# A change to a kernel

A Trainium2 kernel in raw Bass. Each change is traced through the code before it is run; then its result is given, and at the end why.

## The inputs

From the reference program:

~~~python
kernel_name = 'mk_seq_postln_d2_jaxref_r8_1ad02a'
~~~

The reference program's inputs, by name, type and shape:

~~~text
L0_attn_x: float32 [4, 512, 256]
L0_attn_Wq: float32 [256, 256]
L0_attn_Wk: float32 [256, 256]
L0_attn_Wv: float32 [256, 256]
L0_attn_Wo: float32 [256, 256]
L0_attn_Wb: float32 [256, 16]
L0_ffn_amp_w: float32 [256, 256]
L0_ffn_amp_b: float32 [256]
L0_ffn_ph_w: float32 [256, 256]
L0_ffn_ph_b: float32 [256]
L0_ffn_ent_w: float32 [2, 256, 1024]
L0_ffn_ent_b: float32 [2, 1024]
L0_ffn_ent_pw: float32 [2, 1024, 256]
L0_ffn_ent_pb: float32 [2, 256]
L0_ffn_path_w: float32 [2, 2, 256, 256]
L0_ffn_path_b: float32 [2, 2, 256]
L0_ffn_phase: float32 [2, 2, 256]
L0_ffn_ln3_g: float32 [2, 256]
L0_ffn_ln3_b: float32 [2, 256]
L0_ffn_ln4_g: float32 [2, 256]
L0_ffn_ln4_b: float32 [2, 256]
L1_attn_c_attn_w: float32 [288, 256]
L1_attn_c_attn_b: float32 [288]
L1_attn_c_proj_w: float32 [256, 256]
L1_attn_c_proj_b: float32 [256]
L1_ffn_Wg: float32 [256, 8]
L1_ffn_W: float32 [8, 256, 256]
L1_ffn_b: float32 [8, 256]
~~~

## The kernel

This version passes the check below. Parts that the changes do not touch are left out, as marked.

~~~python
# ... lines 1 to 3 stand in the diff
from concourse import mybir
ALU = mybir.AluOpType
ACT = mybir.ActivationFunctionType
# ... lines 7 to 12 stand in the diff
KD = D // P
R = 32
NT = N // R
G4 = 4
NG = NT // G4
# ... lines 18 to 21 left out
SLOT = 32
NGRP = B * HG
E = 8
PI = float(np.pi)
# ... lines 26 to 30 left out
    def sem(name):
        held.append(nc.alloc_semaphore(prefix + name))
        return held[-1]
    return sem
def bcast(ap, dims):
    return bass.AP(tensor=ap.tensor, offset=ap.offset, ap=[list(ap.ap[0])] + [list(d) for d in dims])
def rows_bcast(dram, offset, n):
    return bass.AP(tensor=dram.tensor, offset=dram.offset + offset, ap=[[0, P], [1, n]])
def heads_stored(eng, g, i):
    eng.wait_ge(g.q_st[i], 16 * NG // 2)
    eng.wait_ge(g.k_st[i], 16 * 4 * NG // 2)
def phase_qkv(nc, g):
    with ExitStack() as ctx:
        sb = lambda n, s, d=F32: ctx.enter_context(nc.sbuf_tensor(n, s, d))
        sem = semaphores(nc, ctx, "")
        WC = 3 * D + H
        w = sb("l0_wqkvb", [P, KD, WC])
        xT = sb("l0_xT", [P, G4, KD, P])
# ... lines 49 to 55 left out
        ld_x, ld_w, ld_i, ld_c = [sem(f"x_loaded{q}") for q in range(NG)], sem("w_loaded"), sem("identity_loaded"), sem("rope_loaded")
# ... lines 57 to 62 left out
        ps = g.ps
# ... lines 64 to 70 left out
        def _(sp):
            def load_x(q):
                for b in range(B):
                    sp.dma_start(g.X[R * b:R * b + R, G4 * q:G4 * q + G4, :], x_d[b, P * q:P * q + P].rearrange("(c i) d -> i c d", i=R)).then_inc(ld_x[q], 16)
            sp.dma_start(g.idf[:, :], g.ident_d).then_inc(ld_i, 16)
            load_x(0)
            load_x(1)
            sp.dma_start(cosT[:, :, :], g.cos_d).then_inc(ld_c, 16)
            sp.dma_start(sinT[:, :, :], g.sin_d).then_inc(ld_c, 16)
            load_x(2)
            load_x(3)
            for q in range(NG):
                if q == LAST:
                    sp.wait_ge(beta_ok, 2 * NG)
# ... lines 85 to 91 left out
        def _(act):
# ... lines 93 to 95 left out
            def transposed(c):
# ... lines 97 to 99 left out
                nc.scalar.copy(xT[:, c % G4, :, :], ps[:, c % 2, 0:KD * P].rearrange("p (k m) -> p k m", k=KD)).then_inc(xT_sb, 1)
            def rows(c):
# ... lines 102 to 104 left out
                nc.scalar.copy(qk[:, c % 8, :], ps[:, 2 + c % 2, :]).then_inc(qk_sb, 1)
            def k_operands(c):
                q, o = c // G4, c % G4 * R
                act.wait_ge(kT_ps, c + 1)
                nc.scalar.copy(g.KT[:, :, c, :], ps[:, 6, :].rearrange("p (g m) -> p g m", g=HG)).then_inc(kk_sb, 1)
                if q >= 2 and c % G4 == 0:
                    act.wait_ge(g.k_st[q % 2], 16 * 4 * (q // 2))
                nc.scalar.copy(QKT[q % 2][:, 4:8, :, o:o + R], ps[:, 6, :].rearrange("p (x b i) -> p x b i", x=4, b=B)).then_inc(kk_sb, 1)
            def exp(q):
                be = g.beta[:, q * G4:(q + 1) * G4, :]
                act.wait_ge(v_sb, (q + 1) * G4)
                nc.scalar.activation(be, be, ACT.Exp, scale=-1.0).then_inc(bexp, 1)
# ... lines 117 to 120 left out
            def k_rows(q):
                act.wait_ge(kn_ok, q + 1)
                nc.scalar.copy(g.VK[:, q * G4:(q + 1) * G4, :, HD:2 * HD], g.KBP[:, q * G4:(q + 1) * G4, :, 0:HD]).then_inc(kr_ok, 1)
# ... lines 124 to 159 left out
        def _(dve):
# ... lines 161 to 188 left out
            def beta_steps(q):
                be = g.beta[:, q * G4:(q + 1) * G4, :]
# ... lines 191 to 287 left out
def phase_delta(nc, g):
    ps = g.ps
    UW = g.KT
    NV, NB2 = 4, 2 * NT
    with ExitStack() as both:
        sb = lambda n, s, d=F32: both.enter_context(nc.sbuf_tensor(n, s, d))
        VA = g.VK[:, :, :, :].rearrange("p c h e -> p (c h e)")[:, 0:NV * 2 * N].rearrange("p (v f j q b e) -> p v f j q b e", v=NV, f=2, j=4, q=2, b=B)
        VC = sb("v_new_and_ones", [P, 2, H, 2 * HD])
        IS = sb("eye_and_state", [P, 2, 2, B, HD])
# ... lines 297 to 299 left out
def delta_blocks(nc, g, ps, UW, VC, IS, eye, own):
    with ExitStack() as ctx:
        sb = lambda n, s, d=F32: ctx.enter_context(nc.sbuf_tensor(n, s, d))
        sem = semaphores(nc, ctx, "")
# ... lines 304 to 478 left out
def delta_scan(nc, g, ps, UW, VA, VC, IS, eye, own, NV, NB2):
    with ExitStack() as ctx:
        sem = semaphores(nc, ctx, "")
        mask_ld, ones_ok = sem("mask_loaded"), sem("ones_rows")
        g.maskq = g.forever.enter_context(nc.sbuf_tensor("mask_q_rows", [P, N], F32, side="right"))
        g.QS, g.KS = (g.ring.enter_context(nc.sbuf_tensor(n, [P, g.NS, HG, N], F32, side="right")) for n in ("q_heads", "kb_heads"))
# ... lines 485 to 509 left out
        def _(dve):
            def state(s, f):
# ... lines 512 to 514 left out
                st = IS[:, f, :, :, :].rearrange("p q b e -> p (q b e)")
# ... lines 516 to 591 left out
def phase_attention(nc, g, name, OT, QT, KT, streamed, max_row, va):
    with ExitStack() as ctx:
        sb = lambda n, s, d=F32: ctx.enter_context(nc.sbuf_tensor(f"{name}_{n}", s, d))
        sem = semaphores(nc, ctx, f"{name}_")
        ps = g.ps
# ... lines 597 to 600 left out
        zero_ok, row_ps, row_ok = sem("max_rows_zeroed"), sem("score_rows_psum"), sem("row_unit_done")
# ... lines 602 to 617 left out
        def _(pe):
# ... lines 619 to 662 left out
            pe.wait_ge(zero_ok, 1)
# ... lines 664 to 680 left out
        def _(dve):
            nc.vector.memset(mx[:, :, :, :], 0.0).then_inc(zero_ok, 1)
            dve.wait_ge(zero_ok, 1)
            for n, (G, u) in enumerate(ROW_ORDER):
                b, gq = G // HG, G % HG
                dve.wait_ge(row_ps, n + 1)
                if u < UNITS:
# ... lines 688 to 694 left out
                    last.then_inc(row_ok, 1)
                else:
                    if G >= 2:
                        dve.wait_ge(e_ps, 2 * UNITS * (G - 1))
                    nc.vector.tensor_tensor(QM[:, G % 2, :], QT(b, gq), ps[:, row_bank(G, UNITS, 0), :], ALU.add).then_inc(row_ok, 1)
        @block.scalar
        def _(act):
            def out_group(G):
                b, gq = G // HG, G % HG
                act.wait_ge(pv_ok, G + 1)
                nc.scalar.copy(OT[:, gq, :, R * b:R * b + R], ps[:, PV_BANK, :].rearrange("p (c i) -> p c i", c=NT)).then_inc(ot_sb, 1)
# ... lines 706 to 726 left out
class LayerNorm:
    def __init__(self, nc, ctx, name, eps):
        self.nc = nc
        sb = lambda n, s: ctx.enter_context(nc.sbuf_tensor(f"{name}_{n}", s, F32))
        sem = semaphores(nc, ctx, f"{name}_")
        self.eps = eps
        self.st, self.mv, self.sd, self.rs = sb("stats", [P, 4, 6]), sb("mean_var", [P, 4, 2]), sb("std", [P, 4, 1]), sb("rstd", [P, 4, 1])
        self.nm, self.nm_ok = sb("neg_mean_rstd", [P, 4, 1]), sem("neg_mean_rstd_ok")
        self.st_ok, self.mv_ok, self.sd_ok, self.rs_ok, self.y_ok = sem("stats_ok"), sem("mean_var_ok"), sem("std_ok"), sem("rstd_ok"), sem("normalized")
    def stats(self, dve, n, x):
        nc, s = self.nc, n % 4
        if n >= 4:
            dve.wait_ge(self.y_ok, n - 3)
        nc.vector.bn_stats(self.st[:, s, :], x).then_inc(self.st_ok, 1)
    def mean_var(self, dve, n):
        dve.wait_ge(self.st_ok, n + 1)
        self.nc.vector.bn_aggr(self.mv[:, n % 4, :], self.st[:, n % 4, :]).then_inc(self.mv_ok, 1)
    def std(self, act, n):
        act.wait_ge(self.mv_ok, n + 1)
        if n >= 4:
            act.wait_ge(self.rs_ok, n - 3)
        self.nc.scalar.activation(self.sd[:, n % 4, :], self.mv[:, n % 4, 1:2], ACT.Sqrt, bias=self.eps).then_inc(self.sd_ok, 1)
    def rstd(self, dve, n):
        dve.wait_ge(self.sd_ok, n + 1)
        self.nc.vector.reciprocal(self.rs[:, n % 4, :], self.sd[:, n % 4, :]).then_inc(self.rs_ok, 1)
    def shift(self, dve, n):
        s = n % 4
        dve.wait_ge(self.rs_ok, n + 1)
        self.nc.vector.scalar_tensor_tensor(out=self.nm[:, s, :], in0=self.mv[:, s, 0:1], scalar=-1.0, in1=self.rs[:, s, :],
                                            op0=ALU.mult, op1=ALU.mult).then_inc(self.nm_ok, 1)
    def apply_act(self, act, n, out, x):
        s = n % 4
        act.wait_ge(self.nm_ok, n + 1)
        self.nc.scalar.activation(out, x, ACT.Identity, scale=self.rs[:, s, :], bias=self.nm[:, s, :]).then_inc(self.y_ok, 1)
    def apply(self, dve, n, out, x):
        s = n % 4
        dve.wait_ge(self.rs_ok, n + 1)
        self.nc.vector.tensor_scalar(out, x, self.mv[:, s, 0:1], self.rs[:, s, :], ALU.subtract, ALU.mult).then_inc(self.y_ok, 1)
def phase_out_proj(nc, g, OT):
    with ExitStack() as ctx:
        sb = lambda n, s, d=F32: ctx.enter_context(nc.sbuf_tensor(f"l1p_{n}", s, d))
        sem = semaphores(nc, ctx, "l1p_")
        ps = g.ps
        W, bias = g.cpT, g.cpb
# ... lines 771 to 776 stand in the diff
        LAG = 7
# ... lines 778 to 787 stand in the diff
                if c >= 2:
                    pe.wait_ge(on_ok, c - 1)
                for q in range(HG):
                    last = nc.tensor.transpose(ps[:, c % 2, q * P:(q + 1) * P], OT[:, q, c, :], g.idf[:, :])
                last.then_inc(o_ps, 1)
            def headsT(c):
                pe.wait_ge(on_ok, c + 1)
                if c >= 2:
                    pe.wait_ge(t_sb, c - 1)
                for k in range(KD):
                    last = nc.tensor.transpose(ps[:, 2 + c % 2, k * P:(k + 1) * P], on[:, c % 2, k * P:(k + 1) * P], g.idf[:, :])
                last.then_inc(t_ps, 1)
            def project(c):
                pe.wait_ge(t_sb, c + 1)
                if c >= 2:
                    pe.wait_ge(u_ok, c - 1)
                for k in range(KD):
                    last = nc.tensor.matmul(ps[:, 4 + c % 2, 0:D], onT[:, c % 2, k, :], W[:, k, :], start=(k == 0), stop=(k == KD - 1))
                last.then_inc(y_ps, 1)
            def xpose(c):
                pe.wait_ge(ln.y_ok, c + 1)
# ... lines 809 to 815 stand in the diff
                    pe.wait_ge(gate_ld, 16)
                pe.wait_ge(x_sb, c + 1)
                for k in range(KD):
                    last = nc.tensor.matmul(ps[:, 7, c * E:(c + 1) * E], g.xTm[:, c, k, :], g.Wg[:, k, :], start=(k == 0), stop=(k == KD - 1))
# ... lines 820 to 822 left out
            for c in range(NT + LAG):
# ... lines 824 to 831 left out
                if c > LAG:
                    logits(c - LAG - 1)
            logits(NT - 1)
        @block.vector
        def _(dve):
            def heads(c):
                dve.wait_ge(o_ps, c + 1)
                if c >= 2:
                    dve.wait_ge(t_ps, c - 1)
                v = ps[:, c % 2, :].rearrange("p (h e) -> p h e", h=H)
                nc.vector.reciprocal(rec[:, c % 2, :], v[:, :, HD]).then_inc(rec_ok, 1)
                dve.wait_ge(rec_ok, c + 1)
                nc.vector.tensor_tensor(on[:, c % 2, :].rearrange("p (h e) -> p h e", h=H), v[:, :, 0:HD],
                                        bcast(rec[:, c % 2, :], [[1, H], [0, HD]]), ALU.mult).then_inc(on_ok, 1)
            def residual(c):
                dve.wait_ge(y_ps, c + 1)
                dve.wait_ge(b_ok, c + 1)
                nc.vector.tensor_tensor(g.X[:, c, :], g.X[:, c, :], ps[:, 4 + c % 2, 0:D], ALU.add).then_inc(u_ok, 1)
            for c in range(NT + 4):
                if c < NT:
                    heads(c)
                if 4 <= c:
                    ln.rstd(dve, c - 4)
                if 2 <= c < NT + 2:
                    residual(c - 2)
                if 4 <= c:
                    ln.shift(dve, c - 4)
                if 2 <= c < NT + 2:
                    dve.wait_ge(u_ok, c - 1)
                    ln.stats(dve, c - 2, g.X[:, c - 2, :])
                    ln.mean_var(dve, c - 2)
        @block.scalar
        def _(act):
            for c in range(NT + LAG):
                if c < NT:
                    act.wait_ge(t_ps, c + 1)
                    if c >= 2:
                        act.wait_ge(y_ps, c - 1)
                    nc.scalar.copy(onT[:, c % 2, :, :], ps[:, 2 + c % 2, 0:KD * P].rearrange("p (k m) -> p k m", k=KD)).then_inc(t_sb, 1)
# ... lines 871 to 877 stand in the diff
        @block.gpsimd
# ... lines 879 to 884 stand in the diff
        for q in range(2):
            sp.dma_start(g.pw[:, l, q, :, :], d["L0_ffn_path_w"][l, q].rearrange("(k p) n -> p k n", p=P)).then_inc(g.path_ld, 16)
    sp.dma_start(g.Wap[:, :, 0:D], d["L0_ffn_amp_w"].rearrange("(k p) n -> p k n", p=P)).then_inc(g.ffn_ld, 16)
    sp.dma_start(g.Wap[:, :, D:], d["L0_ffn_ph_w"].rearrange("(k p) n -> p k n", p=P)).then_inc(g.ffn_ld, 16)
    sp.dma_start(g.bap[:, 0:D], rows_bcast(d["L0_ffn_amp_b"], 0, D)).then_inc(g.ffn_ld, 16)
    sp.dma_start(g.bap[:, D:], rows_bcast(d["L0_ffn_ph_b"], 0, D)).then_inc(g.ffn_ld, 16)
    for x, n in enumerate(("ln4_g", "ln4_b")):
        sp.dma_start(g.gb_last[:, x, :], rows_bcast(d["L0_ffn_" + n], D, D)).then_inc(g.ffn_ld, 16)
VECS = [("phase", 8), ("path_b", 8), ("ent_b", 16), ("ln3_g", 4), ("ln4_g", 4), ("ln3_b", 4), ("ln4_b", 4), ("ent_pb", 4)]
VEC0 = {n: sum(w for _, w in VECS[:i]) for i, (n, _) in enumerate(VECS)}
NVEC = sum(w for _, w in VECS)
def load_early_ffn_weights(sp, g):
    d = g.d
    for n, w in VECS:
        v = d["L0_ffn_" + n]
        sp.dma_start(g.vec_rows[VEC0[n]:VEC0[n] + w, :], bass.AP(tensor=v.tensor, offset=v.offset, ap=[[P, w], [1, P]])).then_inc(g.early_ld, 16)
# ... lines 901 to 908 left out
def phase_proj_weights(nc, g, OT):
    KF = 4 * D // P
    with ExitStack() as ctx:
        sb = lambda n, s, d=F32: ctx.enter_context(nc.sbuf_tensor(f"l0p_{n}", s, d))
        sem = semaphores(nc, ctx, "l0p_")
        ps = g.ps
        W = sb("wo", [P, KD, D])
        rec, on, onT = sb("inv_sum", [P, 2, H]), sb("heads", [P, 2, D]), sb("headsT", [P, 2, KD, P])
# ... lines 917 to 926 left out
        o_ps, rec_ok, on_ok, t_ps, t_sb, y_ps, u_ok = (sem("rows_psum"), sem("inv_sum_ok"), sem("heads_ok"), sem("headsT_psum"), sem("headsT_sbuf"), sem("proj_psum"), sem("residual_added"))
        wo_ld, w_ps, w_free, mod_st, sin_ok, path_st, fold_st = (sem("wo_loaded"), sem("weight_step_psum"), [sem(f"weight_bank_read{i}") for i in range(2)], sem("modulation"),
                                                               sem("sines"), sem("path_weights"), sem("folded"))
        mean_st, slot_ok, quad_st, const_ok = sem("weight_means"), sem("bias_slots"), sem("quadratics"), sem("constants")
        ln = LayerNorm(nc, ctx, "l0p", g.eps[:, 0:1])
# ... lines 932 to 947 left out
        def _(pe):
# ... lines 949 to 954 left out
            def project(c):
                if c == 0:
                    pe.wait_ge(wo_ld, 16)
                pe.wait_ge(t_sb, c + 1)
                if c >= 2:
                    pe.wait_ge(u_ok, c - 1)
                for k in range(KD):
                    last = nc.tensor.matmul(ps[:, 4 + c % 2, 0:D], onT[:, c % 2, k, :], W[:, k, :], start=(k == 0), stop=(k == KD - 1))
                last.then_inc(y_ps, 1)
            def tile(c):
                if c + 1 < NT:
                    rows(c + 1)
                pe.wait_ge(on_ok, c + 1)
                if c >= 2:
                    pe.wait_ge(t_sb, c - 1)
                for k in range(KD):
                    last = nc.tensor.transpose(ps[:, 2 + c % 2, k * P:(k + 1) * P], on[:, c % 2, k * P:(k + 1) * P], g.idf[:, :])
                last.then_inc(t_ps, 1)
                if c:
                    project(c - 1)
# ... lines 975 to 978 left out
            def columns():
                pe.wait_ge(g.early_ld, 16 * EARLY_LOADS)
                nc.tensor.transpose(bank("cols")[:, 0:NVEC], g.vec_rows[0:NVEC, :], g.idf[0:NVEC, 0:NVEC]).then_inc(w_ps, 1)
# ... lines 982 to 993 left out
            def ent_product(l, m):
# ... lines 995 to 999 left out
                nc.tensor.matmul(o[:, m * P:(m + 1) * P], g.idf[:, :], g.idf[:, :], start=False, stop=True).then_inc(w_ps, 1)
# ... lines 1001 to 1127 left out
        def _(dve):
# ... lines 1129 to 1136 left out
            def tile(c):
                if 4 <= c:
                    ln.rstd(dve, c - 4)
                if 2 <= c < NT + 2:
                    dve.wait_ge(y_ps, c - 1)
                    nc.vector.tensor_tensor(g.X[:, c - 2, :], g.X[:, c - 2, :], ps[:, 4 + c % 2, 0:D], ALU.add).then_inc(u_ok, 1)
                if c < NT:
                    heads(c)
                if 4 <= c:
                    ln.shift(dve, c - 4)
                if 2 <= c < NT + 2:
                    dve.wait_ge(u_ok, c - 1)
                    ln.stats(dve, c - 2, g.X[:, c - 2, :])
                    ln.mean_var(dve, c - 2)
# ... lines 1151 to 1157 left out
            def step(ins):
                n[0] += 1
                ins.then_inc(mod_st, 1)
                dve.wait_ge(mod_st, n[0])
# ... lines 1162 to 1227 left out
            def slots():
# ... lines 1229 to 1281 left out
            def tile(c):
                if c < NT:
                    act.wait_ge(t_ps, c + 1)
                    if c >= 2:
                        act.wait_ge(y_ps, c - 1)
                    nc.scalar.copy(onT[:, c % 2, :, :], ps[:, 2 + c % 2, 0:KD * P].rearrange("p (k m) -> p k m", k=KD)).then_inc(t_sb, 1)
                if 3 <= c < NT + 3:
                    ln.std(act, c - 3)
                if 5 <= c:
                    ln.apply_act(act, c - 5, g.X[:, c - 5, :], g.X[:, c - 5, :])
# ... lines 1292 to 1374 left out
def phase_ffn(nc, g):
    with ExitStack() as ctx:
        sb = lambda n, s, d=F32: ctx.enter_context(nc.sbuf_tensor(f"ffn_{n}", s, d))
        sem = semaphores(nc, ctx, f"ffn_")
        ps = g.ps
# ... lines 1380 to 1382 left out
        xT = sb("xT", [P, 4, KD, P])
# ... lines 1384 to 1387 left out
        t_ps, t_sb, z_ps, z_ok, sg_ok, ar_ok, sn_ok, h0_ok, c_ok = (sem("T_psum"), sem("T_sbuf"), sem("z_psum"), sem("z_rows"), sem("sigmoid_tanh"),
                                                                  sem("sine_args"), sem("sines"), sem("h0_rows"), sem("const"))
        m_ps, sq_ok, ie_ok, ch_ok, sr_ok = sem("products_psum"), sem("squares_summed"), sem("inner_products_sbuf"), [sem(f"deviation_sums{q}") for q in range(NG)], sem("deviation_roots")
        y_ps, y_sq, s4_ok, r4_ok, hz_ok, xb_ok, fx_ok = (sem("y_psum"), sem("y_squares"), sem("std4_ok"), sem("rstd4_ok"), sem("h_rows"), sem("x_plus_beta"), sem("x_plus_h"))
        ln = LayerNorm(nc, ctx, "ffnln", g.eps[:, 0:1])
# ... lines 1393 to 1598 left out
        def _(dve):
# ... lines 1600 to 1625 left out
                def step(ins):
                    n[0] += 1
                    ins.then_inc(ch_ok[q], 1)
                    if n[0] not in (1, 5, 13, 14):
                        dve.wait_ge(ch_ok[q], n[0])
# ... lines 1631 to 1653 left out
            def last_rows(c):
                dve.wait_ge(s4_ok, c + 1)
                nc.vector.reciprocal(rs[:, c:c + 1], sd[:, c:c + 1]).then_inc(r4_ok, 1)
# ... lines 1657 to 1660 left out
                nc.vector.tensor_tensor(g.X[:, c, :], g.X[:, c, :], U[:, c, :], ALU.add).then_inc(fx_ok, 1)
# ... lines 1662 to 1664 left out
            def shift(c):
                ln.rstd(dve, c)
                ln.shift(dve, c)
# ... lines 1668 to 1696 left out
        def _(pool):
            for c in range(NT):
                pool.wait_ge(t_ps, T_AT["x", c] + 1)
                nc.gpsimd.tensor_tensor(g.X[:, c, :], g.X[:, c, :], g.gb_last[:, 1, :], ALU.add).then_inc(xb_ok, 1)
            pool.wait_ge(h0_ok, NG)
            nc.gpsimd.memset(g.wq[:, :, :, :, :], 0.0).then_inc(w_pad, 1)
V_ROW = HD + 1
def load_l1_qkv(sp, g):
# ... lines 1705 to 1710 left out
    cb = d["L1_attn_c_attn_b"]
    sp.dma_start(g.qk_bias[:, :], g.slot_one_d).then_inc(g.l1_ld, 16)
    sp.wait_ge(g.l1_ld, 16 * 5)
    for j in range(4):
        for x in range(HG + 1):
            o = HD * (4 * x + j) if x < HG else D
            sp.dma_start(g.qk_bias[SLOT * j:SLOT * j + HD, x:x + 1], bass.AP(tensor=cb.tensor, offset=o, ap=[[1, HD], [1, 1]])).then_inc(g.l1_ld, 16)
    for s in range(2):
        r = SLOT * s + V_ROW
        sp.dma_start(g.qk_bias[r:r + HD // 2, HG:HG + 1], bass.AP(tensor=cb.tensor, offset=D + HD + HD // 2 * s, ap=[[1, HD // 2], [1, 1]])).then_inc(g.l1_ld, 16)
    sp.dma_start(g.cpb[:, :], rows_bcast(d["L1_attn_c_proj_b"], 0, D)).then_inc(g.l1_ld, 16)
L1_LOADS = 5 + 4 * (HG + 1) + 3
def phase_l1_qkv(nc, g):
    with ExitStack() as ctx:
        sem = semaphores(nc, ctx, f"l1q_")
        ps = g.ps
        q_ps, q_sb, v_ps, v_ok, one = sem("qT_psum"), sem("qT_sbuf"), sem("v_psum"), sem("v_ok"), sem("ones")
# ... lines 1728 to 1730 left out
        def _(pe):
# ... lines 1732 to 1738 left out
            for u, (b, x) in enumerate(UNIT):
# ... lines 1740 to 1747 left out
        def _(act):
            for u, (b, x) in enumerate(UNIT):
                act.wait_ge(q_ps, u + 1)
                dst = g.QT1[:, x, b, :] if x < HG else g.KT1[:, b, :]
                nc.scalar.activation(dst, ps[:, 4 + u % 2, :], ACT.Identity, bias=g.qk_bias[:, x:x + 1]).then_inc(q_sb, 1)
        @block.vector
        def _(dve):
            nc.vector.memset(g.VA1[:, :, HD:2 * HD], 1.0).then_inc(one, 1)
            for b in range(B):
# ... lines 1757 to 1884 stand in the diff
        g.ps = ctx.enter_context(nc.psum_tensor("psum", [P, 8, 512], F32))
        g.out_stored = ctx.enter_context(nc.semaphore("output_stored"))
        g.X = sb("x_rows", [P, NT, D])
        g.idf = sb("identity", [P, P])
        g.forever = ctx
        g.eps = sb("epsilons", [P, 2])
        g.NS = 2
        g.q_st, g.k_st = ([ctx.enter_context(nc.semaphore(f"{n}_heads_stored{i}")) for i in range(2)] for n in ("q", "k"))
        g.beta_st = ctx.enter_context(nc.semaphore("beta_stored"))
        g.heads_ld = [ctx.enter_context(nc.semaphore(f"heads_loaded{i}")) for i in range(B)]
# ... lines 1895 to 1898 left out
        with ExitStack() as c2:
            sb2 = lambda n, s, d=F32: c2.enter_context(nc.sbuf_tensor(n, s, d))
# ... lines 1901 to 1919 left out
        g.l1_ld, g.ffn_ld, g.path_ld, g.early_ld = (ctx.enter_context(nc.semaphore(n)) for n in ("l1_params_loaded", "ffn_params_loaded", "path_weights_loaded", "ent_weights_loaded"))
        with ExitStack() as c2:
            sb2 = lambda n, s, d=F32: c2.enter_context(nc.sbuf_tensor(n, s, d))
# ... lines 1923 to 1930 left out
            with ExitStack() as raw:
                g.pw = raw.enter_context(nc.sbuf_tensor("path_w", [P, 2, 2, KD, D], F32))
                phase_proj_weights(nc, g, OT)
            if upto <= 3:
                return
# ... lines 1936 to 1942 stand in the diff
            sb2 = lambda n, s, d=F32: c2.enter_context(nc.sbuf_tensor(n, s, d))
            OT = sb2("l1_heads_out", [P, HG, NT, P])
            with ExitStack() as c3:
                g.QT1 = c3.enter_context(nc.sbuf_tensor("l1_q_heads", [P, HG, B, N], F32, side="right"))
# ... lines 1947 to 1952 stand in the diff
        phase_moe(nc, g)
def consts():
    low = np.float32(-3e38)
    q, k = np.arange(P)[:, None], np.arange(P)[None, :]
    slot = np.arange(P)[:, None] % SLOT
    col, own = np.arange(HD)[None, :], np.arange(2 * B * HD)[None, :]
    inv = (1.0 / (np.float32(10000.0) ** (np.arange(0, HD, 2, dtype=np.float32) / np.float32(HD)))).astype(np.float32)
    th = (np.arange(N, dtype=np.float32)[:, None] * inv).astype(np.float32)
    cos, sin = np.cos(th), np.sin(th)
    lay = lambda a: np.ascontiguousarray(np.tile(a.reshape(NT, R, HD).transpose(1, 0, 2), (B, 1, 1)), dtype=np.float32)
    return {
        "ident": np.eye(P, dtype=np.float32),
# ... lines 1965 to 1970 stand in the diff
    }
_INS = ["L0_attn_x", "L0_attn_Wq", "L0_attn_Wk", "L0_attn_Wv", "L0_attn_Wo", "L0_attn_Wb", "L0_ffn_amp_w", "L0_ffn_amp_b",
        "L0_ffn_ph_w", "L0_ffn_ph_b", "L0_ffn_ent_w", "L0_ffn_ent_b", "L0_ffn_ent_pw", "L0_ffn_ent_pb", "L0_ffn_path_w",
        "L0_ffn_path_b", "L0_ffn_phase", "L0_ffn_ln3_g", "L0_ffn_ln3_b", "L0_ffn_ln4_g", "L0_ffn_ln4_b",
        "L1_attn_c_attn_w", "L1_attn_c_attn_b", "L1_attn_c_proj_w", "L1_attn_c_proj_b", "L1_ffn_Wg", "L1_ffn_W", "L1_ffn_b"]
def build(nc, arrays, upto=99):
    g = Ctx()
# ... lines 1978 to 1989 stand in the diff
    from concourse.bass_utils import run_bass_kernel_spmd as _run
    nc = _bacc.Bacc("TRN2", target_bir_lowering=False, num_devices=1)
    arrays = {n: np.ascontiguousarray(inputs[n]) for n in _INS}
    arrays.update(consts())
# ... lines 1994 to 1996 left out
~~~

## The check

Each version is built for the chip and then run in the instruction-level simulator with its race detector on. The run must end, and the outputs must be finite and agree with the reference within bounds. A version can fail by a data race, a semaphore race, a deadlock, NaN or inf, wrong values, a read of memory that it has not written, or a refusal by the build. The simulator fills memory that was never written with NaN and refuses most reads of bytes that still belong to an earlier tile.

## Change 1, to the kernel above

~~~diff
--- before.py
+++ after.py
@@ -1,3 +1,4 @@
+import itertools
 from contextlib import ExitStack
 import numpy as np
 import concourse.bass as bass
@@ -7,6 +8,7 @@
 AX = mybir.AxisListType
 F32 = mybir.dt.float32
 BF16 = mybir.dt.bfloat16
+I32 = mybir.dt.int32
 P = 128
 B, N, D, H = 4, 512, 256, 16
 HD = D // H
@@ -771,6 +773,7 @@
         rec, on, onT = sb("inv_sum", [P, 2, H]), sb("heads", [P, 2, D]), sb("headsT", [P, 2, KD, P])
         o_ps, rec_ok, on_ok, t_ps, t_sb, y_ps, u_ok, b_ok = (sem("rows_psum"), sem("inv_sum_ok"), sem("heads_ok"), sem("headsT_psum"), sem("headsT_sbuf"),
                                                            sem("proj_psum"), sem("residual_added"), sem("bias_added"))
+        zero, zero_ok = sb("zeros", [P, ZW]), sem("zeros_ok")
         gate_ld, x_ps, x_sb = sem("gate_loaded"), sem("xT_psum"), sem("xT_sbuf")
         ln = LayerNorm(nc, ctx, "l1p", g.eps[:, 0:1])
         block = ctx.enter_context(nc.Block())
@@ -778,10 +781,15 @@
         @block.sync
         def _(sp):
             sp.dma_start(g.Wg[:, :, :], g.d["L1_ffn_Wg"].rearrange("(k p) n -> p k n", p=P)).then_inc(gate_ld, 16)
-            sp.dma_start(g.be[:, :], g.d["L1_ffn_b"]).then_inc(g.we_ld, 16)
+            sp.dma_start(g.route[:, :], g.route_d).then_inc(g.route_ld, 16)
+            sp.dma_start(g.be[:, :, :], bass.AP(tensor=g.d["L1_ffn_b"].tensor, offset=g.d["L1_ffn_b"].offset, ap=[[E * D, 1], [1, E * D]])).then_inc(g.we_ld, 16)
             for e in range(E):
                 sp.dma_start(g.We[:, :, e, :], g.d["L1_ffn_W"][e].rearrange("(k p) n -> p k n", p=P)).then_inc(g.we_ld, 16)
+            sp.wait_ge(zero_ok, 1)
+            for i in range(NZERO):
+                sp.dma_start(bass.AP(tensor=g.sorted_d.tensor, offset=g.sorted_d.offset + i * P * ZW, ap=[[ZW, P], [1, ZW]]), zero[:, :]).then_inc(g.zero_st, 16)
             sp.wait_ge(gate_ld, 16)
+            sp.wait_ge(g.zero_st, 16 * NZERO)
         @block.tensor
         def _(pe):
             def rows(c):
@@ -809,7 +817,7 @@
                 if c:
                     pe.wait_ge(x_sb, c)
                 for k in range(KD):
-                    last = nc.tensor.transpose(ps[:, 6, k * P:(k + 1) * P], g.X[:, c, k * P:(k + 1) * P], g.idf[:, :])
+                    last = nc.tensor.transpose(ps[:, 6, k * P:(k + 1) * P], g.XR[:, c, k * P:(k + 1) * P], g.idf[:, :])
                 last.then_inc(x_ps, 1)
             def logits(c):
                 if c == 0:
@@ -871,7 +879,7 @@
                 if 3 <= c < NT + 3:
                     ln.std(act, c - 3)
                 if 5 <= c < NT + 5:
-                    ln.apply_act(act, c - 5, g.X[:, c - 5, :], g.X[:, c - 5, :])
+                    ln.apply_act(act, c - 5, g.XR[:, c - 5, 0:D], g.X[:, c - 5, :])
                 if c >= LAG:
                     act.wait_ge(x_ps, c - LAG + 1)
                     nc.scalar.copy(g.xTm[:, c - LAG, :, :], ps[:, 6, 0:KD * P].rearrange("p (k m) -> p k m", k=KD)).then_inc(x_sb, 1)
@@ -879,6 +887,8 @@
         def _(pool):
             for c in range(NT):
                 nc.gpsimd.tensor_tensor(g.X[:, c, :], g.X[:, c, :], bias[:, :], ALU.add).then_inc(b_ok, 1)
+                if c == 3:
+                    nc.gpsimd.memset(zero[:, :], 0.0).then_inc(zero_ok, 1)
 def load_ffn_weights(sp, g):
     d = g.d
     for l in range(2):
@@ -1757,128 +1767,168 @@
                 dve.wait_ge(v_ps, b + 1)
                 src = ps[:, 6 + b % 2, :].rearrange("p (t s e) -> p t s e", t=4, s=4)[:, :, 0:2, V_ROW:V_ROW + HD // 2]
                 nc.vector.tensor_copy(g.VA1[:, 4 * b:4 * b + 4, 0:HD].rearrange("p t (s e) -> p t s e", s=2), src).then_inc(v_ok, 1)
+NTS = NT + E - 1
+XW = D + 2
+LOADS = [(t, 1) for t in range(4)] + [(t, 2) for t in range(4, 12, 2)] + [(12, 4), (16, 4), (20, 3)]
+NZERO = 6
+ZW = NTS * XW // NZERO
+ROUTE = list(itertools.accumulate((0, NT, E * E, NTS, NT, P)))
 def phase_moe(nc, g):
     with ExitStack() as ctx:
         sb = lambda n, s, d=F32: ctx.enter_context(nc.sbuf_tensor(f"moe_{n}", s, d))
         sem = semaphores(nc, ctx, f"moe_")
         ps = g.ps
-        We, Wg, be = g.We, g.Wg, g.be
-        xT = g.xTm
-        lg, pr, rk, cb = sb("logits", [P, NT, E]), sb("exps", [P, NT, E]), sb("rank", [P, NT, E]), sb("combine", [P, NT, E])
-        mxl, sm, first = sb("neg_max", [P, NT]), sb("inv_sum", [P, NT]), sb("first_rank", [P, NT])
-        cT = sb("combineT", [E, NT, P])
-        order = sb("order", [P, E])
-        NB = 4
-        acc = sb("acc", [P, NB, D])
-        or_ok, gt, ex_ok, cb_ok, ct_ps, ct_sb, b_ps, y_ps, a_ok = (
-            sem("order_ok"), sem("gate_steps"), sem("exps_ok"), sem("combine_ok"),
-            sem("combineT_psum"), sem("combineT_sbuf"), sem("bias_psum"), sem("expert_psum"), sem("accumulated"))
-        st = g.out_stored
+        We, be, XR, rt = g.We, g.be, g.XR, g.route
+        lim, below, tile_no, row_no, before = (rt[:, ROUTE[i]:ROUTE[i + 1]] for i in range(5))
+        lg, pr, oh = sb("logits", [P, NT, E]), sb("exps", [P, NT, E]), sb("choice", [P, NT, E])
+        mxl, sm, first = sb("max", [P, NT]), sb("sum", [P, NT]), sb("first_rank", [P, NT])
+        cs, cm, tl, tm, st, en = (sb("tile_choices", [P, E]), sb("over_limit", [P, E, NT]), sb("tiles", [P, E]), sb("tiles_below", [P, E, E]), sb("first_tile", [P, E]), sb("end_tile", [P, E]))
+        pf, pos, slot = sb("slots", [P, NT, E]), sb("slot", [P, NT]), sb("slot_int", [P, NT], I32)
+        te, expert = sb("tiles_past", [P, NTS, E]), sb("tile_expert", [P, NTS], I32)
+        ef = sb("tile_expert_f", [P, NTS])
+        order, ones = sb("order", [P, E]), sb("ones", [P, P])
+        xs, row = sb("sorted_rows", [P, NTS, XW]), sb("row_int", [P, NTS], I32)
+        xT, yo = sb("sorted_T", [P, 2, KD, P]), sb("out_rows", [P, 4, D])
+        or_ok, gt, ex_ok, id_ok, pre_ps, cnt_ps, slot_ok, expert_ok = (sem("order_ok"), sem("gate_steps"), sem("exps_ok"), sem("row_numbers"), sem("before_psum"), sem("count_psum"),
+                                                                      sem("slots_ok"), sem("experts_ok"))
+        sorted_st, x_ld = sem("rows_sorted"), [sem(f"sorted_loaded{i}") for i in range(len(LOADS))]
+        t_ps, t_sb, y_ps, u_ok, row_ok = sem("sortedT_psum"), sem("sortedT_sbuf"), sem("expert_psum"), sem("residual_added"), sem("row_int_ok")
+        out_st = g.out_stored
         ln = LayerNorm(nc, ctx, "moeln", g.eps[:, 0:1])
         block = ctx.enter_context(nc.Block())
-        NE2 = E // 2
-        YB = [2, 3, 4, 5, 6, 7]
-        NA = E + 1
+        load_of = [i for i, (t0, n) in enumerate(LOADS) for _ in range(n)]
         @block.sync
         def _(sp):
-            for c in range(NT):
-                sp.wait_ge(ln.y_ok, c + 1)
-                for b in range(B):
-                    sp.dma_start(g.out[b, c * R:(c + 1) * R, :], g.X[R * b:R * b + R, c, :]).then_inc(st, 16)
-            sp.wait_ge(st, 16 * B * NT)
+            sp.wait_ge(sorted_st, 16 * NT)
+            for i, (t0, n) in enumerate(LOADS):
+                if i % 2 == 0:
+                    sp.dma_start(xs[:, t0:t0 + n, :], g.sorted_d[t0 * P:(t0 + n) * P].rearrange("(t p) n -> p t n", p=P)).then_inc(x_ld[i], 16)
+            sp.wait_ge(out_st, 16 * NTS)
         @block.tensor
         def _(pe):
-            def experts(c):
-                for e2 in range(NE2):
-                    n = c * NE2 + e2
-                    if n == len(YB) - 1:
-                        pe.wait_ge(gt, 1)
-                    if n >= len(YB):
-                        m, r = (n - len(YB)) // NE2, (n - len(YB)) % NE2
-                        pe.wait_ge(a_ok, NA * m + 1 + 2 * (r + 1))
-                    for k in range(KD):
-                        last = nc.tensor.matmul(ps[:, YB[n % len(YB)], :], xT[:, c, k, :], We[:, k, 2 * e2:2 * e2 + 2, :].rearrange("p e n -> p (e n)"),
-                                                start=(k == 0), stop=(k == KD - 1))
-                    last.then_inc(y_ps, 1)
-            def biases(c):
-                if c >= 2:
-                    pe.wait_ge(a_ok, NA * (c - 2) + 1)
-                nc.tensor.matmul(ps[:, c % 2, 0:D], cT[:, c, :], be[:, :], start=True, stop=True).then_inc(b_ps, 1)
+            pe.wait_ge(gt, 6)
+            pe.wait_ge(or_ok, E + 1)
+            nc.tensor.matmul(ps[:, 0, 0:NT * E], before, oh[:, :, :].rearrange("p c e -> p (c e)"), start=True, stop=False)
+            for c in range(NT - 1):
+                last = nc.tensor.matmul(ps[:, 0, (c + 1) * E:NT * E], ones[:, :], bcast(oh[:, c, :], [[0, NT - 1 - c], [1, E]]), start=False, stop=(c == NT - 2))
+            last.then_inc(pre_ps, 1)
+            pe.wait_ge(gt, 7)
+            nc.tensor.matmul(ps[:, 1, 0:E], ones[:, :], cs[:, :], start=True, stop=True).then_inc(cnt_ps, 1)
+            pe.wait_ge(expert_ok, 1)
             pe.wait_ge(g.we_ld, 16 * (1 + E))
-            experts(0)
-            pe.wait_ge(cb_ok, 1)
-            for q in range(NG):
-                if q >= 2:
-                    pe.wait_ge(ct_sb, q - 1)
-                for j in range(G4):
-                    last = nc.tensor.transpose(ps[0:E, q % 2, j * P:(j + 1) * P], cb[:, q * G4 + j, :], g.idf[:, :])
-                last.then_inc(ct_ps, 1)
-            pe.wait_ge(ct_sb, NG)
-            biases(0)
-            for c in range(1, NT):
-                biases(c)
-                experts(c)
+            def sortedT(t):
+                pe.wait_ge(x_ld[load_of[t]], 16)
+                if t == 0:
+                    pe.wait_ge(slot_ok, 1)
+                if t >= 2:
+                    pe.wait_ge(t_sb, t - 1)
+                for k in range(KD):
+                    last = nc.tensor.transpose(ps[:, 2 + t % 2, k * P:(k + 1) * P], xs[:, t, k * P:(k + 1) * P], g.idf[:, :])
+                last.then_inc(t_ps, 1)
+            def product(t):
+                e = pe.value_load(expert[0:1, t:t + 1], min_val=0, max_val=E - 1)
+                pe.wait_ge(t_sb, t + 1)
+                if t >= 2:
+                    pe.wait_ge(u_ok, t - 1)
+                for k in range(KD):
+                    nc.tensor.matmul(ps[:, 4 + t % 2, 0:D], xT[:, t % 2, k, :], We[:, k, bass.ds(e, 1), :].rearrange("p e n -> p (e n)"), start=(k == 0), stop=False)
+                nc.tensor.matmul(ps[:, 4 + t % 2, 0:D], ones[0:1, :], be[0:1, bass.ds(e, 1), :].rearrange("p e n -> p (e n)"), start=False, stop=True).then_inc(y_ps, 1)
+            sortedT(0)
+            for t in range(NTS):
+                if t + 1 < NTS:
+                    sortedT(t + 1)
+                product(t)
         @block.scalar
         def _(act):
             act.wait_ge(gt, 3)
             nc.scalar.activation(pr[:, :, :], lg[:, :, :], ACT.Exp).then_inc(ex_ok, 1)
-            for q in range(NG):
-                act.wait_ge(ct_ps, q + 1)
-                nc.scalar.copy(cT[:, q * G4:(q + 1) * G4, :], ps[0:E, q % 2, :].rearrange("p (c m) -> p c m", c=G4)).then_inc(ct_sb, 1)
-            for c in range(NT):
-                ln.std(act, c)
+            act.wait_ge(sorted_st, 16 * NT)
+            for i, (t0, n) in enumerate(LOADS):
+                if i % 2:
+                    act.dma_start(xs[:, t0:t0 + n, :], g.sorted_d[t0 * P:(t0 + n) * P].rearrange("(t p) n -> p t n", p=P)).then_inc(x_ld[i], 16)
+            for t in range(NTS + 3):
+                if t < NTS:
+                    act.wait_ge(t_ps, t + 1)
+                    if t >= 2:
+                        act.wait_ge(y_ps, t - 1)
+                    nc.scalar.copy(xT[:, t % 2, :, :], ps[:, 2 + t % 2, 0:KD * P].rearrange("p (k m) -> p k m", k=KD)).then_inc(t_sb, 1)
+                if 1 <= t <= NTS:
+                    ln.std(act, t - 1)
+                if 3 <= t:
+                    s = t - 3
+                    if s >= 4:
+                        act.wait_ge(out_st, 16 * (s - 3))
+                    ln.apply_act(act, s, yo[:, s % 4, :], xs[:, s, 0:D])
         @block.gpsimd
         def _(pool):
             for e in range(E):
                 nc.gpsimd.memset(order[:, e:e + 1], float(E - e)).then_inc(or_ok, 1)
+            nc.gpsimd.memset(ones[:, :], 1.0).then_inc(or_ok, 1)
+            pool.wait_ge(g.route_ld, 16)
+            nc.gpsimd.tensor_copy(XR[:, :, D + 1], row_no).then_inc(id_ok, 1)
+            pool.wait_ge(g.zero_st, 16 * NZERO)
+            pool.wait_ge(gt, 9)
+            pool.wait_ge(id_ok, 1)
+            pool.wait_ge(slot_ok, 1)
+            for c in range(NT):
+                nc.gpsimd.indirect_dma_start(out=g.sorted_d, out_offset=bass.IndirectOffsetOnAxis(ap=slot[:, c:c + 1], axis=0), in_=XR[:, c, :], in_offset=None,
+                                             bounds_check=NTS * P - 1, oob_is_err=False).then_inc(sorted_st, 16)
+            for t in range(NTS):
+                pool.wait_ge(ln.y_ok, t + 1)
+                pool.wait_ge(row_ok, t + 1)
+                nc.gpsimd.indirect_dma_start(out=g.out.rearrange("b n d -> (b n) d"), out_offset=bass.IndirectOffsetOnAxis(ap=row[:, t:t + 1], axis=0), in_=yo[:, t % 4, :], in_offset=None,
+                                             bounds_check=B * N - 1, oob_is_err=False).then_inc(out_st, 16)
         @block.vector
         def _(dve):
             per_tile = lambda t: bcast(t[:, :], [[1, NT], [0, E]])
+            n = [0]
+            def step(ins):
+                n[0] += 1
+                ins.then_inc(gt, 1)
+                dve.wait_ge(gt, n[0])
             dve.wait_ge(g.logits_ps, 1)
-            nc.vector.tensor_copy(lg[:, :, :], ps[:, 7, 0:NT * E].rearrange("p (c e) -> p c e", c=NT)).then_inc(gt, 1)
-            dve.wait_ge(gt, 1)
-            nc.vector.tensor_reduce(mxl[:, :], lg[:, :, :], AX.X, ALU.max).then_inc(gt, 1)
-            dve.wait_ge(gt, 2)
-            nc.vector.tensor_tensor(lg[:, :, :], lg[:, :, :], per_tile(mxl), ALU.subtract).then_inc(gt, 1)
-            dve.wait_ge(gt, 3)
+            step(nc.vector.tensor_copy(lg[:, :, :], ps[:, 7, 0:NT * E].rearrange("p (c e) -> p c e", c=NT)))
+            step(nc.vector.tensor_reduce(mxl[:, :], lg[:, :, :], AX.X, ALU.max))
+            step(nc.vector.tensor_tensor(lg[:, :, :], lg[:, :, :], per_tile(mxl), ALU.subtract))
             dve.wait_ge(or_ok, E)
-            nc.vector.scalar_tensor_tensor(out=rk[:, :, :], in0=lg[:, :, :], scalar=0.0, in1=bcast(order[:, :], [[0, NT], [1, E]]),
-                                           op0=ALU.is_equal, op1=ALU.mult).then_inc(gt, 1)
-            dve.wait_ge(gt, 4)
-            nc.vector.tensor_reduce(first[:, :], rk[:, :, :], AX.X, ALU.max).then_inc(gt, 1)
-            dve.wait_ge(gt, 5)
-            nc.vector.tensor_tensor(rk[:, :, :], rk[:, :, :], per_tile(first), ALU.is_equal).then_inc(gt, 1)
+            step(nc.vector.scalar_tensor_tensor(out=oh[:, :, :], in0=lg[:, :, :], scalar=0.0, in1=bcast(order[:, :], [[0, NT], [1, E]]), op0=ALU.is_equal, op1=ALU.mult))
+            step(nc.vector.tensor_reduce(first[:, :], oh[:, :, :], AX.X, ALU.max))
+            step(nc.vector.tensor_tensor(oh[:, :, :], oh[:, :, :], per_tile(first), ALU.is_equal))
+            step(nc.vector.tensor_reduce(cs[:, :], oh[:, :, :].rearrange("p c e -> p e c"), AX.X, ALU.add))
             dve.wait_ge(ex_ok, 1)
-            nc.vector.tensor_reduce(sm[:, :], pr[:, :, :], AX.X, ALU.add).then_inc(gt, 1)
-            dve.wait_ge(gt, 7)
-            nc.vector.reciprocal(sm[:, :], sm[:, :]).then_inc(gt, 1)
-            dve.wait_ge(gt, 8)
-            nc.vector.tensor_tensor(cb[:, :, :], rk[:, :, :], per_tile(sm), ALU.mult).then_inc(cb_ok, 1)
-            dve.wait_ge(cb_ok, 1)
-            def add(c):
-                s = c % NB
-                dve.wait_ge(b_ps, c + 1)
-                if c >= NB:
-                    dve.wait_ge(ln.y_ok, c - NB + 1)
-                nc.vector.tensor_tensor(acc[:, s, :], g.X[:, c, :], ps[:, c % 2, 0:D], ALU.add).then_inc(a_ok, 1)
-                for e in range(E):
-                    n = c * NE2 + e // 2
-                    if e % 2 == 0:
-                        dve.wait_ge(y_ps, n + 1)
-                    dve.wait_ge(a_ok, NA * c + e + 1)
-                    nc.vector.scalar_tensor_tensor(out=acc[:, s, :], in0=ps[:, YB[n % len(YB)], (e % 2) * D:(e % 2 + 1) * D], scalar=cb[:, c, e:e + 1],
-                                                   in1=acc[:, s, :], op0=ALU.mult, op1=ALU.add).then_inc(a_ok, 1)
-                dve.wait_ge(a_ok, NA * (c + 1))
-                ln.stats(dve, c, acc[:, s, :])
-            def normalize(c):
-                ln.rstd(dve, c)
-                ln.apply(dve, c, g.X[:, c, :], acc[:, c % NB, :])
-            for c in range(NT):
-                add(c)
-                ln.mean_var(dve, c)
-                if c:
-                    normalize(c - 1)
-            normalize(NT - 1)
+            step(nc.vector.tensor_reduce(sm[:, :], pr[:, :, :], AX.X, ALU.add))
+            step(nc.vector.reciprocal(XR[:, :, D], sm[:, :]))
+            dve.wait_ge(cnt_ps, 1)
+            dve.wait_ge(g.route_ld, 16)
+            step(nc.vector.tensor_tensor(cm[:, :, :], bcast(ps[:, 1, 0:E], [[1, E], [0, NT]]), bcast(lim, [[0, E], [1, NT]]), ALU.is_gt))
+            step(nc.vector.tensor_reduce(tl[:, :], cm[:, :, :], AX.X, ALU.add))
+            step(nc.vector.tensor_tensor(tm[:, :, :], bcast(tl[:, :], [[0, E], [1, E]]), below.rearrange("p (e x) -> p e x", e=E), ALU.mult))
+            step(nc.vector.tensor_reduce(st[:, :], tm[:, :, :], AX.X, ALU.add))
+            dve.wait_ge(pre_ps, 1)
+            step(nc.vector.scalar_tensor_tensor(out=pf[:, :, :], in0=bcast(st[:, :], [[0, NT], [1, E]]), scalar=float(P), in1=ps[:, 0, 0:NT * E].rearrange("p (c e) -> p c e", c=NT),
+                                                op0=ALU.mult, op1=ALU.add))
+            step(nc.vector.tensor_tensor(pf[:, :, :], pf[:, :, :], oh[:, :, :], ALU.mult))
+            step(nc.vector.tensor_reduce(pos[:, :], pf[:, :, :], AX.X, ALU.add))
+            nc.vector.tensor_copy(slot[:, :], pos[:, :]).then_inc(slot_ok, 1)
+            step(nc.vector.tensor_tensor(en[:, :], st[:, :], tl[:, :], ALU.add))
+            step(nc.vector.tensor_tensor(te[:, :, :], bcast(tile_no, [[1, NTS], [0, E]]), bcast(en[:, :], [[0, NTS], [1, E]]), ALU.is_ge))
+            step(nc.vector.tensor_reduce(ef[:, :], te[:, :, :], AX.X, ALU.add))
+            nc.vector.tensor_scalar(expert[:, :], ef[:, :], float(E - 1), None, ALU.min).then_inc(expert_ok, 1)
+            for t in range(NTS + 2):
+                if t < NTS:
+                    dve.wait_ge(x_ld[load_of[t]], 16)
+                    nc.vector.tensor_scalar(row[:, t:t + 1], xs[:, t, D + 1:D + 2], -1.0, float(2 * B * N), ALU.mult, ALU.add).then_inc(row_ok, 1)
+                    dve.wait_ge(y_ps, t + 1)
+                    nc.vector.scalar_tensor_tensor(out=xs[:, t, 0:D], in0=ps[:, 4 + t % 2, 0:D], scalar=xs[:, t, D:D + 1], in1=xs[:, t, 0:D], op0=ALU.mult, op1=ALU.add).then_inc(u_ok, 1)
+                if 1 <= t <= NTS:
+                    ln.rstd(dve, t - 1)
+                if t < NTS:
+                    dve.wait_ge(u_ok, t + 1)
+                    ln.stats(dve, t, xs[:, t, 0:D])
+                if 1 <= t <= NTS:
+                    ln.shift(dve, t - 1)
+                if t < NTS:
+                    ln.mean_var(dve, t)
 def program(nc, g, upto=99):
     with ExitStack() as ctx:
         sb = lambda n, s, d=F32: ctx.enter_context(nc.sbuf_tensor(n, s, d))
@@ -1936,7 +1986,8 @@
             phase_ffn(nc, g)
             if upto <= 4:
                 return
-        g.We, g.Wg, g.be = sb("expert_w", [P, KD, E, D]), sb("gate_w", [P, KD, E]), sb("expert_b", [E, D])
+        g.We, g.Wg = sb("expert_w", [P, KD, E, D]), sb("gate_w", [P, KD, E])
+        g.route_ld, g.zero_st = ctx.enter_context(nc.semaphore("routing_consts_loaded")), ctx.enter_context(nc.semaphore("sorted_zeroed"))
         g.we_ld, g.logits_ps = ctx.enter_context(nc.semaphore("expert_weights_loaded")), ctx.enter_context(nc.semaphore("logits_psum"))
         g.xTm = g.rows32k[:, 0:NT * KD * P].rearrange("p (c k m) -> p c k m", c=NT, k=KD)
         with ExitStack() as c2:
@@ -1947,6 +1998,7 @@
                 g.KT1 = c3.enter_context(nc.sbuf_tensor("l1_k_heads", [P, B, N], F32, side="right"))
                 phase_l1_qkv(nc, g)
                 phase_attention(nc, g, "l1", OT, lambda b, gq: g.QT1[:, gq, b, :], lambda b, gq: g.KT1[:, b, :], False, HD, lambda b, kb, h: g.VA1[:, 4 * b + kb, :])
+            g.XR, g.route, g.be = (ctx.enter_context(nc.sbuf_tensor(n, s, F32, side="right")) for n, s in (("rows_and_choice", [P, NT, XW]), ("routing_consts", [P, ROUTE[-1]]), ("expert_b", [1, E, D])))
             phase_out_proj(nc, g, OT)
             if upto <= 5:
                 return
@@ -1965,6 +2017,8 @@
         "maskq": np.concatenate([np.zeros((P, N - P), np.float32), np.where(k > q, low, np.float32(0))], 1),
         "chain": np.concatenate([np.where(slot == col, 1, 0), np.where(slot >= HD, -1, 0),
                                  np.where((q // R == own // HD % B) & (q % R // CH == own // (B * HD)), 1, 0)], 1).astype(np.float32),
+        "route": np.concatenate([np.tile(P * np.arange(NT), (P, 1)), np.tile(np.tril(np.ones((E, E)), -1).reshape(1, -1), (P, 1)), np.tile(np.arange(NTS), (P, 1)),
+                                 2 * B * N - (N * (q // R) + R * np.arange(NT)[None, :] + q % R), q < k], 1).astype(np.float32),
         "ones": np.ones((1, N), np.float32),
         "slot_one": np.tile((np.arange(P)[:, None] % SLOT == HD) & (np.arange(HG + 1)[None, :] == HG), 1).astype(np.float32),
         "cos": lay(np.concatenate([cos, cos], 1)), "sin": lay(np.concatenate([-sin, sin], 1)),
@@ -1978,12 +2032,13 @@
     d = {n: nc.dram_tensor(f"in_{n}_dram", a.shape, mybir.dt.from_np(a.dtype), kind="ExternalInput").ap() for n, a in arrays.items()}
     g.x_in, g.Wq, g.Wk, g.Wv, g.Wo, g.Wb = (d[n] for n in _INS[:6])
     g.d = d
-    g.ident_d, g.maskq_d, g.slot_one_d, g.chain_d, g.ones_d, g.cos_d, g.sin_d = (d[n] for n in ("ident", "maskq", "slot_one", "chain", "ones", "cos", "sin"))
+    g.ident_d, g.maskq_d, g.slot_one_d, g.chain_d, g.route_d, g.ones_d, g.cos_d, g.sin_d = (d[n] for n in ("ident", "maskq", "slot_one", "chain", "route", "ones", "cos", "sin"))
     g.out = nc.dram_tensor("out_0_dram", (B, N, D), F32, kind="ExternalOutput").ap()
     scratch = lambda n, s, t: nc.dram_tensor(n, s, t, kind="Internal").ap()
     g.heads_d = scratch("heads_scratch", (2, P, HG * B * N), F32)
     g.gram_d, g.inv_d = scratch("gram_scratch", (2, P, 2, NT * P), F32), scratch("inverse_scratch", (2, P, CH * P), F32)
     g.beta_d = scratch("beta_scratch", (P, NT * H), F32)
+    g.sorted_d = scratch("sorted_scratch", (NTS * P, XW), F32)
     program(nc, g, upto)
 def kernel(**inputs):
     import concourse.bacc as _bacc
~~~

### Trace

1. Hunks in order.
   - `itertools` and `I32` are added.
   - `phase_out_proj` gains `zero`, `zero_ok`, loads of `g.route` and `g.be`, six stores of zeros to `g.sorted_d` on `g.zero_st`, and normalized rows in `g.XR`.
   - `phase_moe` changes from eight dense experts to sorting rows by expert. It uses PSUM banks 0, 1, 2-3, 4-5 and 7, semaphores `gt`, `sorted_st`, `x_ld[i]`, `slot_ok`, `expert_ok`, `row_ok` and `out_st`, and four `yo` slots.
   - `program` allocates `XR`, `route` and `be` on the right side. `consts` adds `route`, and `build` adds the DRAM scratch.

2. Sizes. `NTS` = 16+8-1 = 23, `XW` = 258, and 23*258 = 5934, so `ZW` = 989. Six stores of 128*989 floats give 759552, which is 23*128*258, so every scratch word is zeroed. `LOADS` covers 4 + 8 + 4 + 4 + 3 = 23 tiles. `ROUTE` is [0,16,80,103,119,247], and the constant parts have widths 16, 64, 23, 16 and 128. They agree.

3. Does zeroing precede the scatter? The memset increments `zero_ok`; SP waits for 1 and then stores. SP waits for `16 * NZERO` = 96, which is the full total, and Pool waits for the same total before its scatter. That closes the write order on the scratch.

4. Who writes XR? Columns 0:D are written by `apply_act` in the earlier block, and its transpose waits for `ln.y_ok`. Column D comes from the ninth `step`, the reciprocal. Counting gives copy 1, max 2, subtract 3, rank 4, first 5, choice 6, `cs` 7, sum 8, reciprocal 9. Pool waits for `gt` 9. Column D+1 is Pool's copy, guarded by `id_ok`. All 258 columns have writers before the scatter.

5. Are the positions right?
   - `before[q,k]` is q<k, so `before.T @ oh` counts earlier partitions. The 15 further matmuls add tile c to columns (c+1)*8 up to 128: 120 columns for c=0, 64 for c=7 and 8 for c=14. Only the first has `start=True`, and it covers all 128 columns, so the later ones accumulate.
   - PE waits for `gt` 6 and `or_ok` 9, so `oh` and `ones` exist.
   - `lim` = 0,128,... makes `tl` a ceiling. `below` keeps x<e, so `st` is the first tile. The slot is 128*st + prefix. At most 23 tiles arise from 2048 rows and eight experts, so slots stay below 2944.

6. Row numbers: row_no is 4096 - r, and DVE computes 4096 - value = r. An unused slot holds 0 and gives 4096, above `B * N - 1` = 2047, and `oob_is_err=False` skips it. Its x and its probability are zero, so its normalized value is finite thanks to eps. No NaN follows.

7. Are the PSUM banks shared at one time? DVE reads bank 7 before PE's first matmul, by `gt` 6. Bank 1 is read after `cnt_ps` and bank 0 after `pre_ps`; PE is then on neither bank. For t=2, the transpose into bank 2 waits for `t_sb` 1 and the product into bank 4 waits for `u_ok` 1. For t=22 the waits are 21 and 21. Each names the last reader of that bank, so no conflict is left.

8. Can the pipeline jam? DVE `stats(t)` waits for `y_ok` t-3, produced by ACT `apply_act(t-4)` in iteration t-1. That needs `nm_ok` from DVE iteration t-3. ACT's copy t needs `t_ps` t+1, issued by PE before product(t-1) completes its trip. With t=4, apply 0 runs at ACT iteration 3 after shift 0 at DVE iteration 1. The last trips (t=23 on DVE, t=25 on ACT) have matching producers. No cycle appears.

9. In-place xs: DVE overwrites tile t after `y_ps` t+1. The product consumed xT, whose copy followed the transposes, so the PE read is over. ACT reads xs after `nm_ok`, which follows `u_ok` through the statistics. `row` is a separate buffer and `row_ok` guards it.

10. Operand legality. `value_load` follows `expert_ok` and its value is clamped to 7. The bias matmul has K=1 on both operands. DVE takes one PSUM tensor in each instruction. The DMA into `g.be` pairs a [1,8,256] destination with a [1,2048] source; element counts are equal, but the Trainium skill does not say how the builder compares shapes. Space cannot be totalled, because allocations are left out.

11. How are the four `yo` slots released? ACT has `act.wait_ge(out_st, 16 * (s - 3))` before writing slot s%4. Pool issues one indirect DMA per tile, gated only by `ln.y_ok` t+1 and `row_ok` t+1, each incrementing the same `out_st` by 16. At s=4, ACT waits for 16. Applies 0, 1, 2 and 3 are already issued, so output DMAs 0-3 may all be in flight. Must the 16 come from DMA 0? Pool never waits for one output DMA before the next.

12. The DMA page of the Trainium skill states that the count climbs by one per SDMA engine, and that two DMAs in flight sharing one semaphore can let a wait pass before the older one has fully landed. Here some engines could finish DMA 1 while another still reads `yo[:, 0, :]` for DMA 0; the sum reaches 16 and ACT overwrites slot 0. At s=12 the wait is 144, while DMAs 8 to 11 may contribute besides 0 to 7. At s=22 it is 304, with DMAs 19 to 21 possibly outstanding. Nothing orders those increments against the wait.

13. Do the other DMA waits share the flaw? `sorted_st` waits for 16*16, the full total; `zero_st`, `we_ld` and SP's final `16 * NTS` are full totals too. `x_ld[i]` has one semaphore per load. The kept kernel splits `q_st` and `k_st` by parity and `x_loaded` by q. Of these, only `out_st` has a partial wait with later DMAs in flight. The scatters touch distinct rows by step 5, so their lack of mutual order is harmless if real indices are used.

14. Weighing: the arithmetic, bank use and pipeline hold. The first fault expected is the partial wait on `out_st` at s=4, a wait that increments of DMAs 0 to 3 can meet together. It is also a possible overwrite of `yo`, but the ambiguous count is the root. A pass remains possible if Pool's one queue is treated as completing in order. Smaller risks are the shape pair of step 10 and SBUF space. The forecast is a semaphore race.

Verdict before the run: it fails with a semaphore race (chance of passing: 36 in 100).

### Result

The version failed with a semaphore race.

~~~text
SemaphoreRace: Activation (I-12774) waits for semaphore $100 output_stored >= 16, which can be met by Pool (I-12992) (incremented it to 16) and also by Pool (I-13007) (incremented it to 64): on hardware the wait may pass after either.
~~~

## Trying a fix

Steps 11 and 12 found it: `output_stored >= 16` is ACT's wait at s=4. Pool's I-12992 raises the count to 16 and I-13007 to 64, the fourth of DMAs 0 to 3. Each `yo` slot needs its own completion count.

~~~diff
--- before.py
+++ after.py
@@ -1794,5 +1794,5 @@
         sorted_st, x_ld = sem("rows_sorted"), [sem(f"sorted_loaded{i}") for i in range(len(LOADS))]
         t_ps, t_sb, y_ps, u_ok, row_ok = sem("sortedT_psum"), sem("sortedT_sbuf"), sem("expert_psum"), sem("residual_added"), sem("row_int_ok")
-        out_st = g.out_stored
+        out_st = [g.out_stored] + [g.forever.enter_context(nc.semaphore(f"output_stored{i}")) for i in range(1, 4)]
         ln = LayerNorm(nc, ctx, "moeln", g.eps[:, 0:1])
         block = ctx.enter_context(nc.Block())
@@ -1804,5 +1804,6 @@
                 if i % 2 == 0:
                     sp.dma_start(xs[:, t0:t0 + n, :], g.sorted_d[t0 * P:(t0 + n) * P].rearrange("(t p) n -> p t n", p=P)).then_inc(x_ld[i], 16)
-            sp.wait_ge(out_st, 16 * NTS)
+            for i in range(4):
+                sp.wait_ge(out_st[i], 16 * len(range(i, NTS, 4)))
         @block.tensor
         def _(pe):
@@ -1858,5 +1859,5 @@
                     s = t - 3
                     if s >= 4:
-                        act.wait_ge(out_st, 16 * (s - 3))
+                        act.wait_ge(out_st[s % 4], 16 * (s // 4))
                     ln.apply_act(act, s, yo[:, s % 4, :], xs[:, s, 0:D])
         @block.gpsimd
@@ -1878,5 +1879,5 @@
                 pool.wait_ge(row_ok, t + 1)
                 nc.gpsimd.indirect_dma_start(out=g.out.rearrange("b n d -> (b n) d"), out_offset=bass.IndirectOffsetOnAxis(ap=row[:, t:t + 1], axis=0), in_=yo[:, t % 4, :], in_offset=None,
-                                             bounds_check=B * N - 1, oob_is_err=False).then_inc(out_st, 16)
+                                             bounds_check=B * N - 1, oob_is_err=False).then_inc(out_st[t % 4], 16)
         @block.vector
         def _(dve):
~~~

Before tile s, the wait for `16 * (s // 4)` counts every earlier DMA of that slot. The next one follows `ln.y_ok` s+1, hence the wait, so it cannot help to meet it. The final totals are 96, 96, 96 and 80, together 16*23. Three more semaphores should fit. The main remaining risk is a second fault hidden by the first, such as a data race between the unordered scatters, or wrong values; the pipeline otherwise traced cleanly. Chance of passing: 84 in 100.

The patched version passed the check.

The pass confirms that one semaphore per `yo` slot closes the reported race, and that the three added semaphores and the final waits of 96, 96, 96 and 80 hold under the check; the patched version was not run on a chip. It cures the fault: a scatter's increment can reach a slot's semaphore only after ACT's wait for the slot's earlier ones. All four slots stay in use, so no overlap and no part of the change is given up.

## Why change 1 failed

The deciding rule comes from the DMA page of the Trainium skill: engines finish independently, and later DMAs' early completions can fill a shared count. A chip could therefore overwrite `yo[:, 0, :]` while scatter 0 still reads it (not run).

Before the change, each output DMA read its own rows `g.X[R * b:R * b + R, c, :]`, which were not reused. The one wait on the semaphore was for the full total, `16 * B * NT`, so sharing it was harmless.

The trace in hindsight. The forecast was right. Steps 11 and 12 decided it: they asked whether the 16 had to come from the first scatter, and applied the rule on DMAs that share a semaphore. Recounted, the waits of 144 at s=12 and 304 at s=22 and the 759552 zeroed words hold. Two slips did not bear on the forecast: step 1 counts the load of `g.be` as gained, but the old code loaded it too and the change only gives it another shape; and in step 8 the last DVE trip is t=24, which issues nothing, while t=23 is the last that issues anything.

The result settles step 14's doubt about Pool's queue being treated as completing in order: the checker does not treat it so. The patched version passed, which settles step 10's doubts on the `g.be` shapes and on space for this check.

To carry over. When a ring of buffers is drained by DMAs, compare each reuse wait with how many DMAs on that semaphore may be in flight at that moment. If a DMA that the wait does not count may be issued before the wait, and is not ordered after the completion of those that it counts, the wait does not show that a particular slot's DMA has finished.
